# A change to a kernel

A Trainium2 kernel in raw Bass. Each change is traced through the code before it is run; then its result is given, and at the end why.

## The inputs

From the reference program:

~~~python
kernel_name = 'mk_conv_attn_hybrid_d2_conv_nhwc128_a3e8ec'
~~~

The reference program's inputs, by name, type and shape:

~~~text
x: float32 [8, 56, 56, 128]
L0_conv_w_in: float32 [128, 128]
L0_conv_b_in: float32 [128]
L0_conv_dw_w: float32 [128, 1, 3, 3]
L0_conv_dw_b: float32 [128]
L0_conv_bn_g: float32 [128]
L0_conv_bn_b: float32 [128]
L0_conv_bn_m: float32 [128]
L0_conv_bn_v: float32 [128]
L0_conv_w_off: float32 [128, 72]
L0_conv_b_off: float32 [72]
L0_conv_w_msk: float32 [128, 36]
L0_conv_b_msk: float32 [36]
L0_conv_w_out: float32 [128, 128]
L0_conv_b_out: float32 [128]
L0_conv_ln1_g: float32 [128]
L0_conv_ln1_b: float32 [128]
L0_conv_w_fc1: float32 [128, 512]
L0_conv_b_fc1: float32 [512]
L0_conv_w_fc2: float32 [512, 128]
L0_conv_b_fc2: float32 [128]
L0_conv_ln2_g: float32 [128]
L0_conv_ln2_b: float32 [128]
L0_conv_gamma1: float32 [128]
L0_conv_gamma2: float32 [128]
L1_attn_Wq: float32 [128, 128]
L1_attn_Wk: float32 [128, 128]
L1_attn_Wv: float32 [128, 128]
L1_ffn_router_w: float32 [128, 8]
L1_ffn_router_b: float32 [8]
L1_ffn_expert_w: float32 [8, 128, 128]
L1_ffn_expert_b: float32 [8, 128]
~~~

## The kernel

This version passes the check below. Parts that the changes do not touch are left out, as marked.

~~~python
from contextlib import ExitStack
import concourse.bass as bass
from concourse import mybir
F32 = mybir.dt.float32
I32 = mybir.dt.int32
U32 = mybir.dt.uint32
ALU = mybir.AluOpType
ACT = mybir.ActivationFunctionType
AX = mybir.AxisListType
C = 128
IMG = 56
PAD = IMG + 2
TOK = IMG * IMG
ROWS = 8
CH = ROWS * IMG
NJ = IMG // ROWS
TT = 112
NT = CH // TT
G = 4
CG = C // G
P9 = 9
GP = G * P9
CORNERS = 4
POS = IMG + 1
BLK = 7
SLOTS2 = 7
CONV_AFTER = 2
PARTS = ((0, 4), (4, BLK))
TABLES = 3
LEAD = 8
FIRST = 1
PRIMED = 16
RING = 4
HID = 4 * C
NH = HID // C
NE = 8
NEG = -1.0e30
PT_BANKS = (6, 3)
FC1_BANKS = (6, 3)
K_BANK = 6
ROUTE_BANK = 3
# ... lines 42 to 48 stand in the diff
VALID = DY - 1
NB = (POS + 2 * VALID - 1) // (2 * VALID)
# ... lines 51 to 57 stand in the diff
        self.eng, self.sem, self.n = eng, sem, 0
    def did(self, ins):
        ins.then_inc(self.sem, 1)
        self.n += 1
        return ins
    def wait(self):
        self.eng.wait_ge(self.sem, self.n)
    def restart(self):
        self.wait()
        self.eng.sem_clear(self.sem)
        self.n = 0
def per_parity(j):
    return (NJ + 1) // 2 if j % 2 == 0 else NJ // 2
def build(nc, x, w, consts, out):
    N = x.shape[0]
    NTOK = N * TOK
    TILES = NTOK // 128
    SLOTS = TILES // BLK
    PAIR_TILES = 2 * TOK // 128
    PAIRS = N // 2
    CHUNKS = N * NJ
    assert N % 2 == 0 and PAIRS >= 3 and TILES % RING == 0 and TILES == PAIRS * SLOTS2 * BLK
    table = nc.dram_tensor("column_table", (TABLES * POS * G * PAD, 2 * CG), F32).ap()
# ... lines 81 to 83 left out
    row_d = nc.dram_tensor("dense_rows", (N * NJ, DENSE, ROWS_KEPT, CH), F32).ap()
    ctx = ExitStack()
    def sb(name, shape, dt=F32):
        return ctx.enter_context(nc.sbuf_tensor(name, shape, dt))
    def sem(name):
        return ctx.enter_context(nc.semaphore(name))
    with ctx:
        bank = [ctx.enter_context(nc.psum_tensor(f"bank{i}", [128, 512], F32)) for i in range(8)]
# ... lines 92 to 97 left out
        w_fc2 = sb("w_fc2", [C, NH, C])
        b_fc1 = sb("b_fc1", [C, NH])
# ... lines 100 to 110 left out
        ln_a = sb("ln_a", [128, 2, C])
        ln_c = sb("ln_c", [128, 2, C])
        b_rt = sb("b_rt", [TT, NE])
        b_om = sb("b_om", [TT, 3 * GP])
        grid = sb("grid", [TT, 2, NT, GP])
        gidx = sb("gidx", [TT, NT * GP])
        ioff = sb("ioff", [TT, N])
        causal = sb("causal", [TT, CH])
        lower = sb("lower", [TT, NE * NE])
        xin = sb("xin", [TT, 2, NT, C])
        xpad = sb("xpad", [C, PAD, PAD])
        xflat = sb("xflat", [C, 2, CH])
        proj = sb("proj", [TT, 2, NT, C])
        hT = sb("hT", [C, 2, CH])
        idx_s = sb("idx_s", [TT, NT * GP], U32)
        wts_s = sb("wts_s", [TT, NT * GP * CORNERS])
        dcol = sb("dcol", [128, NB + 2])
        w_out4 = sb("w_out4", [128, C])
        stripes = sb("stripes", [2 * PAD, NB, DY * CG])
        drow = sb("drow", [TT, DENSE, ROWS_KEPT, NT])
        dtmp = sb("dtmp", [TT, 4, DENSE, NT])
        dint = sb("dint", [TT, DENSE, NT], I32)
# ... lines 133 to 141 stand in the diff
        x0 = ring[0:TT].rearrange("p r e c -> p (r e c)")[:, 0:NJ * NT * C]\
            .rearrange("p (j t c) -> p j t c", j=NJ, c=C)
        proj0 = ring[0:TT].rearrange("p r e c -> p (r e c)")[:, NJ * NT * C:2 * NJ * NT * C]\
            .rearrange("p (j t c) -> p j t c", j=NJ, c=C)
        idx_r = sb("idx_r", [128, RING, GP], U32)
        wts_r = sb("wts_r", [128, RING, GP * CORNERS])
        y = sb("y", [128, 2, C])
        yT = sb("yT", [128, 128])
        z = sb("z", [128, BLK, C])
        x1 = sb("x1", [128, BLK, C])
        st = sb("st", [128, BLK, 6])
        mv = sb("mv", [128, BLK, 2])
        nwt = sb("nwt", [128, 6, BLK])
        seed = sb("seed", [128, BLK], I32)
        tin = sb("tin", [TT, 2, NT, C])
        xn = sb("xn", [TT, NT, C])
        xnT = sb("xnT", [C, CH])
        qT = sb("qT", [C, CH])
        kT = sb("kT", [C, NJ, CH])
        v = sb("v", [TT, NJ * NT, C])
        cmax = sb("cmax", [TT, NJ])
        nmax = sb("nmax", [TT, 1])
        rsum = sb("rsum", [TT, 2, NJ])
        rinv = sb("rinv", [TT, 2])
        pT = sb("pT", [TT, 2, NT, TT])
        t1 = sb("t1", [TT, NT, C])
        lg = sb("lg", [TT, NT, NE])
        cmp1, cmp2 = (pT[:, k].rearrange("p t k -> p (t k)")[:, 0:NT * NE * NE]
                      .rearrange("p (t a b) -> p t a b", t=NT, a=NE) for k in range(2))
        rank = sb("rank", [TT, NT * NE])
        gate = sb("gate", [TT, NT, NE])
        sred = sb("sred", [TT, 3, NT])
# ... lines 174 to 179 stand in the diff
            arena[0:TT, 2 * ng * k:2 * ng * (k + 1)].rearrange("p (a e) -> p a e", a=2) for k in range(5))
        rnd = arena[0:TT, 10 * ng:12 * ng].bitcast(I32).rearrange("p (a e) -> p a e", a=2)
        spot = arena[0:TT, 12 * ng:13 * ng]
        msk = arena[0:TT, 13 * ng:14 * ng]
        mred = arena[0:TT, 14 * ng:14 * ng + 3 * NT * G].rearrange("p (a e) -> p a e", a=3)
        hid = arena[:, 0:NH * 512].rearrange("p (m n) -> p m n", m=NH)
        x1T = arena[:, NH * 512:NH * 512 + BLK * 128]
        gamma = z[:, 0:2, :]
        x1s = arena[:, NH * 512 + BLK * 128:NH * 512 + 2 * BLK * 128].rearrange("p (k c) -> p k c", k=BLK)
        picked = arena[0:TT, 14 * ng + 3 * NT * G:].rearrange("p (b e c) -> p b e c", b=2, c=C)
        wts_p = bank[WTS_BANK][:, 0:GP * CORNERS]
        zeros = v[0:PAD, 0:2, :].rearrange("p g d -> p (g d)")
        cst_in = sem("cst_in")
        border_out = sem("border_out")
        x_in = [sem(f"x_in{i}") for i in range(2)]
        table_out = [sem(f"table_out{i}") for i in range(2)]
        iw_out = [sem(f"iw_out{i}") for i in range(2)]
        iw_in = sem("iw_in")
        passed = sem("passed")
        table_zeroed = sem("table_zeroed")
        x0_in = [sem(f"x0_in{j}") for j in range(NJ)]
        ident_in = sem("ident_in")
        w_in_in = sem("w_in_in")
        b_in_in = sem("b_in_in")
        cols_in = sem("cols_in")
        w_om_in = sem("w_om_in")
        b_om_in = sem("b_om_in")
        gathered = [sem(f"gathered{i}") for i in range(RING)]
        xb_in = [sem(f"xb_in{i}") for i in range(2)]
        tok_out = [sem(f"tok_out{i}") for i in range(2)]
        tok_in = [sem(f"tok_in{i}") for i in range(2)]
        o_out = sem("o_out")
        d_rows_out = sem("d_rows_out")
        d_rows_in = sem("d_rows_in")
# ... lines 214 to 280 left out
        dve_steps = sem("dve_steps")
# ... lines 282 to 284 left out
        table_v = table.rearrange("(n y g x) (b d) -> n y g x b d", n=TABLES, y=POS, g=G, x=PAD, b=2)
        table_r = table.rearrange("(n y g x) d -> n y g x d", n=TABLES, y=POS, g=G, x=PAD)
# ... lines 287 to 292 left out
        x_slot = x_tok.rearrange("(s k p) c -> s p k c", k=BLK, p=128)
        tok_slot = tok_d.rearrange("(s k p) c -> s p k c", k=BLK, p=128)
# ... lines 295 to 298 left out
        def zero_borders(eng, n, count):
# ... lines 300 to 302 left out
            for x_ in (0, PAD - 1):
# ... lines 304 to 316 left out
        def follows(k):
            return k % BLK not in (k0 for k0, _ in PARTS)
# ... lines 319 to 324 left out
        def keys(j, c, q):
            return (q + 1) * TT if c == j else CH
# ... lines 327 to 338 left out
        def timeline(eng, first_image, tile, attention, experts_front, mlp, dense):
            def attended(p, a):
                return 2 * p + a // NJ, a % NJ
            def slots(p):
                fixed = isinstance(p, int)
                for n in range(SLOTS2):
# ... lines 345 to 348 left out
                    for h, (k0, k1) in enumerate(PARTS):
                        att = not (fixed and p == 0 and n == 0 and h == 0)
                        i, j = attended(p, 2 * n - 1 + h)
                        now, then = (
# ... lines 353 to 362 left out
                        if att:
                            attention(i, j, h, s, (p, fronts[h]), first, second, extra, now)
                        else:
                            tile(*first)
                            dense(now)
                            tile(*second)
                            tile(*extra)
                        experts_front((i, j) if att else None, (p, fronts[h]) if live[h] else None, third,
                                      2 * s + h, g if att else 0, now)
                        if last:
                            tile(p, n, k1 - 1)
# ... lines 374 to 386 left out
        def _(sp):
# ... lines 388 to 421 left out
            def load_stripes(i):
# ... lines 423 to 425 left out
                sp.wait_ge(d_kept, FIRST + DENSE * i * NJ)
                sp.sem_inc(passed, 1)
                for b in range(2):
                    n = (STRIPES - b + 1) // 2
                    for pair in range(2):
                        y0 = VALID * b + 2 * pair
                        sp.dma_start(stripes[b * PAD:(b + 1) * PAD, 0:n, pair * 2 * CG:(pair + 1) * 2 * CG],
                                     table_r[i % TABLES, y0:y0 + 2 * VALID * (n - 1) + 1:2 * VALID, G - 1]
                                     .rearrange("k x d -> x k d")).then_inc(d_stripes_in, 16)
            def load_rows(i, j, gd, fronts):
                p, f = fronts_done(fronts)
                sp.wait_ge(d_kept, FIRST + DENSE * gd)
# ... lines 438 to 442 left out
                sp.wait_ge(d_rows_out, gd * 16 + 16)
                sp.sem_inc(passed, 1)
                for k in range(DENSE):
                    sp.dma_start(rows[k].rearrange("p a n -> p (a n)"),
                                 row_d[gd, k, 0:2].rearrange("a n -> (a n)").partition_broadcast(2 * PAD))\
                        .then_inc(d_rows_in, 16)
                    for dy in range(DY):
                        sp.dma_start(row_wts[k][dy * CG:(dy + 1) * CG], row_d[gd, k, 2 + dy].partition_broadcast(CG))\
                            .then_inc(d_rows_in, 16)
            def dense(now):
                load_rows(*dense_chunk(*now), (0, LEAD))
# ... lines 454 to 469 left out
            def load_residual(s, half):
                k0, k1 = PARTS[half]
                sp.dma_start(x1[:, k0:k1, :], x_slot[s, :, k0:k1]).then_inc(xb_in[half], 16)
# ... lines 473 to 503 left out
            def tile(p, n, k):
                t = n * BLK + k + RING
# ... lines 506 to 515 left out
            def attention(i, j, h, s, fronts, first, second, extra, now):
# ... lines 517 to 522 left out
            def mlp(s, n, half, last, fronts, n_att, then):
                k0, k1 = PARTS[half]
                if then:
                    i, j, gd = dense_chunk(*then)
                    if j == 0:
                        load_stripes(i)
                    load_rows(i, j, gd, fronts)
                sp.wait_ge(x2_made, FIRST + 2 * s + half + 1)
                sp.sem_inc(passed, 1)
                sp.dma_start(tok_slot[s, :, k0:k1], z[:, k0:k1, :]).then_inc(tok_out[half], 16)
# ... lines 533 to 540 left out
            def experts_front(unit, ahead, third, s, n_att, now):
# ... lines 542 to 553 left out
        def _(pool):
            def const(dst, src):
                pool.dma_start(dst, src).then_inc(cst_in, 16)
# ... lines 557 to 601 left out
            for n in range(TABLES):
                with pool.Fori(ends[n - 1] if n else 0, ends[n]) as q:
                    fill_ring(q, table[0:(n + 1) * POS * G * PAD])
# ... lines 605 to 607 left out
        def _(act):
# ... lines 609 to 618 left out
            def tile(p, n, k):
                if follows(k):
                    turned_tile(p * PAIR_TILES + n * BLK + k - 1)
# ... lines 622 to 624 left out
            def keep_weights(p, n, k):
                t = p * PAIR_TILES + n * BLK + k
# ... lines 627 to 635 left out
            def mlp(s, n, half, last, fronts, n_att, then):
                k0, k1 = PARTS[half]
                cols_ = (k1 - k0) * 128
                turned_tile(s * BLK + k1 - 1)
                act.wait_ge(x1_turned, FIRST + s * 2 + half + 1)
                act.activation(x1T[:, 0:cols_], bank[half][:, 0:cols_], ACT.Copy).then_inc(x1T_kept, 1)
                act.wait_ge(fc2_made, FIRST + s * 2 + half)
                for c in range(NH):
                    act.wait_ge(fc1_made, FIRST + s * (2 * NH) + half * NH + c + 1)
                    act.activation(hid[:, c, 0:cols_], bank[FC1_BANKS[c % 2]][:, 0:cols_], ACT.Gelu,
                                   bias=b_fc1[:, c:c + 1]).then_inc(hid_kept, 1)
            def hats(gd, stage):
                sample, pair = stage // (NB // 2), stage % (NB // 2)
                if pair == 0:
                    act.wait_ge(d_placed, FIRST + DENSE * gd + sample + 1)
                for k in (2 * pair, 2 * pair + 1):
                    if stage:
                        act.wait_ge(d_summed, FIRST + (DENSE * gd + sample) * NB + k - 1)
                    act.activation(hat[k % 2], place[sample], ACT.Abs, bias=dcol[0:2 * PAD, k:k + 1]).then_inc(d_distance, 1)
                act.wait_ge(d_distance, FIRST + DENSE * gd * NB + 2 * stage + 2)
                act.activation(hats2, hats2, ACT.Relu, bias=dcol[0:2 * PAD, NB:NB + 1], scale=-1.0)\
                    .then_inc(d_hat_made, 1)
            def dense(now):
                for stage in range(STAGES):
                    hats(dense_chunk(*now)[2], stage)
            def attention(i, j, h, s, fronts, first, second, extra, now):
                g = i * NJ + j
                gd = dense_chunk(*now)[2] if now else 0
                if now:
                    for stage in range(EARLY):
                        hats(gd, stage)
                act.wait_ge(xn_turned, FIRST + g + 1)
                act.activation(xnT[:, :], bank[XN_BANK][:, 0:CH], ACT.Copy).then_inc(xnT_kept, 1)
                act.wait_ge(qkv_made, FIRST + g * 3 + 1)
                act.activation(qT[:, :], bank[1][:, 0:CH], ACT.Copy, scale=float(C) ** -0.5).then_inc(qkv_kept, 1)
                act.wait_ge(qkv_made, FIRST + g * 3 + 2)
                if j == 0:
                    act.wait_ge(pv_made, FIRST + units(i, 0, 0))
                act.activation(kT[:, j], bank[K_BANK][:, 0:CH], ACT.Copy).then_inc(qkv_kept, 1)
                act.wait_ge(qkv_made, FIRST + g * 3 + 3)
                act.activation(v[:, NT * j:NT * (j + 1), :],
                               bank[3][0:TT, :].rearrange("p (t c) -> p t c", t=NT), ACT.Copy)\
                    .then_inc(qkv_kept, 1)
                if first:
                    tile(*first)
# ... lines 681 to 687 stand in the diff
                        act.wait_ge(t1_made, FIRST + qg - 1)
                    def exponentials(c):
                        n = keys(j, c, q)
                        act.activation(S[:, c, 0:n], S[:, c, 0:n], ACT.Exp, bias=nmax[:, 0:1],
                                       accum_out=rsum[:, q % 2, c:c + 1]).then_inc(p_made, 1)
                    for c in range(min(2, j + 1)):
                        exponentials(c)
                    for c in range(j + 1):
                        if c % 2 == 0:
                            act.wait_ge(p_turned, FIRST + u0 + c + 1)
                            act.wait_ge(pv_made, FIRST + u0 + max(c - 1, 0))
                            n = keys(j, c, q)
                            act.activation(pT[:, 0, 0:n // TT],
# ... lines 701 to 708 stand in the diff
                        tile(*extra)
            def keep_turned(i, c):
                act.wait_ge(f_turned, FIRST + i * NJ + c + 1)
                act.activation(xpad[:, 1 + ROWS * c:1 + ROWS * (c + 1), 1:1 + IMG],
                               bank[1][:, 0:CH].rearrange("c (h w) -> c h w", w=IMG), ACT.Copy)\
                    .then_inc(f_padded, 1)
                act.wait_ge(f_projected, FIRST + i * NJ + max(c - 1, 0))
                act.activation(xflat[:, c % 2].rearrange("c (t r w) -> c r t w", t=NT, w=IMG),
                               bank[1][:, 0:CH].rearrange("c (r t w) -> c r t w", t=NT, w=IMG), ACT.Copy)\
                    .then_inc(f_flat, 1)
            def first_image():
                for c in range(NJ):
                    keep_turned(0, c)
                    if c == CONV_AFTER:
                        hidden(0, 0)
                    if c == NJ - 2:
                        mask_exponentials(0, 0)
                act.wait_ge(consts_made, 3)
            def hidden(fi, fj):
                act.wait_ge(f_convolved, FIRST + fi * NJ + fj + 1)
                act.wait_ge(f_logits, FIRST + fi * NJ + max(fj - 1, 0))
                act.activation(hT[:, fj % 2], bank[1][:, 0:CH], ACT.Gelu,
# ... lines 731 to 734 left out
            def experts_front(unit, ahead, third, s, n_att, now):
                if ahead:
                    p, f = ahead
                    fi, fj = 2 * p + f // NJ, f % NJ
                    if not (isinstance(p, int) and p == 0 and f < LEAD):
                        act.wait_ge(d_kept, FIRST + DENSE * (p * (2 * NJ) + f - LEAD + 2))
# ... lines 741 to 745 left out
                if unit:
# ... lines 747 to 749 left out
                    act.activation(xnT[:, :], bank[0][:, 0:CH], ACT.Copy).then_inc(xmT_kept, 1)
# ... lines 751 to 754 left out
                if unit:
# ... lines 756 to 758 left out
                    for m in range(2 * NT):
                        t, half = m // 2, m % 2
                        if m == 2:
                            act.wait_ge(gate_turned, FIRST + g + 1)
                            act.activation(gT[:, :], bank[0][0:NE, 0:CH], ACT.Copy).then_inc(gT_kept, 1)
# ... lines 764 to 766 left out
                        for e in range(4):
                            ins = act.activation(
                                picked[:, t % 2, 4 * half + e], bank[EXPERT_BANKS[m % 3]][0:TT, e * C:(e + 1) * C],
                                ACT.Copy, scale=gate[:, t, 4 * half + e:4 * half + e + 1])
                        ins.then_inc(picked_made, 1)
            timeline(act, first_image, tile, attention, experts_front, mlp, dense)
        @block.vector
        def _(dve):
# ... lines 775 to 802 left out
            def layer_norm(src, dst, n, p, eps):
# ... lines 804 to 810 left out
                for k in range(n - 1):
                    step.did(dve.tensor_scalar(dst[:, k, :], src[:, k, :], mv[0:p, k, 0:1], r[:, k:k + 1],
                                               ALU.subtract, ALU.mult))
                return dve.tensor_scalar(dst[:, n - 1, :], src[:, n - 1, :], mv[0:p, n - 1, 0:1], r[:, n - 1:n],
                                         ALU.subtract, ALU.mult)
            for edge in (0, PAD - 1):
# ... lines 817 to 852 left out
            def keep_z(s, k):
                t = s * BLK + k
                for half, (k0, k1) in enumerate(PARTS):
                    if k == k0:
# ... lines 857 to 859 left out
            def multiply(p, n, k):
                t = p * PAIR_TILES + n * BLK + k
                r = t % RING
                dve.wait_ge(tile_ready, t + 2)
                dve.wait_ge(y_turned, FIRST + t - (1 if k % BLK else 0))
# ... lines 865 to 870 left out
            def sum_up(p, n, k):
                t = p * PAIR_TILES + n * BLK + k
                dve.wait_ge(weighted, FIRST + t + 1)
                dve.sem_inc(dve_passed, 1)
                step.restart()
                products = ring[:, bass.ds(t % RING, 1)].rearrange("p o e c -> p (o e) c")
                whole = (G - 1) * P9 * CORNERS
                step.did(dve.tensor_reduce(
                    y[:, k % BLK % 2, 0:(G - 1) * CG].rearrange("p (g c) -> p g c", g=G - 1),
                    products[:, 0:whole].rearrange("p (g e) c -> p g c e", g=G - 1), AX.X, ALU.add))
                dve.tensor_reduce(
                    y[:, k % BLK % 2, (G - 1) * CG:], products[:, whole:].rearrange("p e c -> p c e"), AX.X, ALU.add)\
                    .then_inc(y_made, 1)
                if follows(k):
                    keep_z(p * SLOTS2 + n, k - 1)
                step.wait()
                dve.wait_ge(y_made, FIRST + t + 1)
                dve.sem_inc(ring_free, 1)
            def tile(p, n, k):
                multiply(p, n, k)
                sum_up(p, n, k)
            def mlp(s, n, half, last, fronts, n_att, then):
                k0, k1 = PARTS[half]
                nk = k1 - k0
                def shifted(k_):
                    return dve.tensor_tensor(x1s[:, k0:k1, :], x1[:, k0:k1, :],
                                             ln_c[:, k_].unsqueeze(1).broadcast_to([128, nk, C]), ALU.add)
                def normed_and_added(dst, k_):
                    for k in range(k0, k1):
                        step.did(dve.bn_stats(st[:, k, :], z[:, k, :]))
                    step.wait()
                    for k in range(k0, k1):
                        step.did(dve.bn_aggr(mv[:, k, :], st[:, k, :]))
                    step.wait()
                    for k in range(k0, k1):
                        step.did(dve.scalar_tensor_tensor(z[:, k, :], z[:, k, :], mv[:, k, 0:1], ln_a[:, k_],
                                                          ALU.subtract, ALU.mult))
                    r = rsqrt(mv[:, k0:k1, 1], nk, 128, 1e-5, nwt)
                    for k in range(k0, k1):
                        ins = dve.scalar_tensor_tensor(dst[:, k, :], z[:, k, :], r[:, k - k0:k - k0 + 1], x1s[:, k, :],
                                                       ALU.mult, ALU.add)
                        if k < k1 - 1:
                            step.did(ins)
                    return ins
                dve.wait_ge(xb_in[half], s * 16 + 16)
                step.did(shifted(0))
                keep_z(s, k1 - 1)
                dve.wait_ge(z_kept, FIRST + s * BLK + k1)
                normed_and_added(x1, 0).then_inc(x1_made, 1)
                dve.wait_ge(x1_made, FIRST + s * 2 + half + 1)
                step.did(shifted(1))
                dve.wait_ge(fc2_made, FIRST + s * 2 + half + 1)
                dve.tensor_tensor(z[:, k0:k1, :],
                                  bank[4 + half][:, 0:nk * C].rearrange("p (k c) -> p k c", c=C),
                                  b_fc2[:, :].unsqueeze(1).broadcast_to([128, nk, C]), ALU.add)\
                    .then_inc(m_kept, 1)
                dve.wait_ge(m_kept, FIRST + s * 2 + half + 1)
                normed_and_added(z, 1).then_inc(x2_made, 1)
                step.restart()
            def set_places(gd):
                dve.wait_ge(d_rows_in, (gd + 1) * (16 * DENSE * (1 + DY)))
                for k in range(DENSE):
                    step.did(dve.tensor_scalar(rows[k][:, 0], rows[k][:, 0], dcol[0:2 * PAD, NB + 1:NB + 2], 1.0,
                                               ALU.subtract, ALU.min))
                step.wait()
                for k in range(DENSE):
                    dve.scalar_tensor_tensor(place[k], rows[k][:, 0], -1.0, rows[k][:, 1], ALU.max, ALU.add)\
                        .then_inc(d_placed, 1)
            def keep_part(p, f, sample):
                gd = dense_chunk(p, f)[2]
                dve.wait_ge(d_summed, FIRST + (DENSE * gd + sample + 1) * NB)
                if sample == 0:
                    if not (isinstance(p, int) and p == 0 and f < 2):
                        dve.wait_ge(z_made, FIRST + p * PAIR_TILES + (f - 2) // 2 * BLK + (BLK if f % 2 else PARTS[0][1]))
                    dve.tensor_tensor(part[:, f % 2], bank[0][:, 0:CH], row_wts[0], ALU.mult).then_inc(d_kept, 1)
                else:
                    dve.wait_ge(d_kept, FIRST + DENSE * gd + sample)
                    step.did(dve.tensor_tensor(row_wts[sample], bank[0][:, 0:CH], row_wts[sample], ALU.mult))
                    step.wait()
                    dve.tensor_tensor(part[:, f % 2], part[:, f % 2], row_wts[sample], ALU.add).then_inc(d_kept, 1)
            def dense(now):
                set_places(dense_chunk(*now)[2])
                for k in range(DENSE):
                    keep_part(*now, k)
            def attention(i, j, h, s, fronts, first, second, extra, now):
# ... lines 956 to 959 left out
                if now:
                    set_places(dense_chunk(*now)[2])
# ... lines 962 to 967 left out
                def chunk_max(q, c):
                    u0 = units(i, j, q)
                    if c < j:
                        dve.wait_ge(s_made, FIRST + u0 + c + 1)
                        dve.wait_ge(p_turned, FIRST + (units(i, j, q - 1) + c + 1 if q else u0))
                        dve.tensor_scalar(S[:, c], bank[4 + c % 2][0:TT, 0:CH], 1.0, None, ALU.mult, ALU.max,
# ... lines 974 to 981 left out
                        dve.wait_ge(s_masked, FIRST + g * NT + q + 1)
                        step.did(dve.tensor_reduce(cmax[:, j:j + 1], S[:, j, 0:n], AX.X, ALU.max))
                def row_max(q):
                    step.wait()
                    dve.wait_ge(s_copied, FIRST + units_below(i, j, q) + j)
                    dve.wait_ge(p_made, FIRST + units(i, j, q))
                    dve.tensor_reduce(nmax[:, 0:1], cmax[:, 0:j + 1], AX.X, ALU.max, negate=True)\
                        .then_inc(max_made, 1)
                    dve.wait_ge(max_made, FIRST + g * NT + q + 1)
                for c in range(j + 1):
                    chunk_max(0, c)
                row_max(0)
                for q in range(NT):
                    u0 = units(i, j, q)
                    for c in range(j + 1):
                        if c % 2:
                            dve.wait_ge(p_turned, FIRST + u0 + c + 1)
                            dve.wait_ge(pv_made, FIRST + u0 + c - 1)
                            n = keys(j, c, q)
                            dve.tensor_copy(pT[:, 1, 0:n // TT],
                                            bank[3][0:TT, 0:n].rearrange("p (t k) -> p t k", k=TT))\
# ... lines 1003 to 1010 stand in the diff
                    step.did(dve.tensor_reduce(rinv[:, 0:1], rsum[:, q % 2, 0:j + 1], AX.X, ALU.add))
                    step.wait()
                    step.did(dve.reciprocal(rinv[:, 1:2], rinv[:, 0:1]))
                    step.wait()
                    dve.wait_ge(pv_made, FIRST + u0 + j + 1)
                    dve.scalar_tensor_tensor(t1[:, q, :], bank[1][0:TT, 0:C], rinv[:, 1:2], tin[:, buf, q, :],
                                             ALU.mult, ALU.add).then_inc(t1_made, 1)
                    if second and q == 0:
                        multiply(*second)
                    if second and q == 1:
                        sum_up(*second)
                    if extra and q == 2:
                        multiply(*extra)
                    if extra and q == 3:
                        sum_up(*extra)
                step.restart()
            def keep_projected(i, c):
                dve.wait_ge(f_projected, FIRST + i * NJ + c + 1)
                target = proj[:, c % 2]
                if isinstance(i, int) and i == 0:
                    target = proj0[:, c]
# ... lines 1032 to 1047 left out
            def front_positions(i, j):
# ... lines 1049 to 1075 left out
                step.did(dve.scalar_tensor_tensor(spot, low[:, 1], float(G * PAD), low[:, 0], ALU.mult, ALU.add))
# ... lines 1077 to 1107 left out
            def dense_rows(i, j):
# ... lines 1109 to 1132 left out
                for k in range(DENSE):
# ... lines 1134 to 1162 left out
                step.did(dve.scalar_tensor_tensor(
                    gate[:, :, :].rearrange("p t e -> p (t e)"), rank[:, :], 2.0,
                    lg[:, :, :].rearrange("p t e -> p (t e)"), ALU.is_lt, ALU.mult))
                step.wait()
                step.did(dve.tensor_reduce(sred[:, 1], gate[:, :, :], AX.X, ALU.add))
                step.wait()
                step.did(dve.reciprocal(sred[:, 2], sred[:, 1]))
                step.wait()
                dve.tensor_tensor(gate[:, :, :], gate[:, :, :],
                                  sred[:, 2].unsqueeze(2).broadcast_to([TT, NT, NE]), ALU.mult)\
                    .then_inc(gate_made, 1)
            def add_experts(g):
                dve.wait_ge(experts_summed, FIRST + g * NT + NT)
                dve.tensor_tensor(o[:, :, :], bank[ROUTE_BANK][0:TT, :].rearrange("p (t c) -> p t c", t=NT),
                                  t1[:, :, :], ALU.add).then_inc(experts_read, 1)
                dve.wait_ge(experts_read, FIRST + g + 1)
                dve.sem_inc(o_made, 1)
            def experts_front(unit, ahead, third, s, n_att, now):
                if unit:
                    i, j = unit
                    g = i * NJ + j
                    dve.wait_ge(t1_made, FIRST + g * NT + NT)
# ... lines 1185 to 1191 stand in the diff
                if third:
                    multiply(*third)
                if ahead:
                    for c in turned_in(fi, fj):
                        keep_projected(fi, c)
                    front_positions(fi, fj)
                if unit:
                    route(g)
                if third:
                    sum_up(*third)
                if ahead:
                    front_weights(fi, fj)
                if unit:
                    add_experts(g)
                step.restart()
            timeline(dve, first_image, tile, attention, experts_front, mlp, dense)
        @block.tensor
        def _(pe):
            primed(pe, (f_turned, f_projected, f_convolved, f_logits, y_turned, z_made, x1_turned, fc1_made,
                        fc2_made, xn_turned, qkv_made, s_made, p_turned, pv_made, xm_turned, route_made,
                        gate_turned, experts_made, experts_summed, d_summed))
            def banks_left(fronts, n_mlp, n_att):
# ... lines 1214 to 1221 left out
            def sum_columns(i, gd, stage):
                sample, pair = stage // (NB // 2), stage % (NB // 2)
                if stage == 0:
                    pe.wait_ge(d_stripes_in, (i + 1) * 64)
                elif pair == 0:
                    pe.wait_ge(d_kept, FIRST + DENSE * gd + sample)
                pe.wait_ge(d_hat_made, FIRST + gd * STAGES + stage + 1)
                for k in (2 * pair, 2 * pair + 1):
                    high = min(STRIPES - 2 * k, 2) * PAD
                    pe.matmul(bank[0][:, 0:CH], stripes[0:high, k, :], hat[k % 2][0:high],
                              start=(k == 0), stop=(k == NB - 1)).then_inc(d_summed, 1)
            def dense(now):
                i, _, gd = dense_chunk(*now)
                for stage in range(STAGES):
                    sum_columns(i, gd, stage)
                pe.wait_ge(d_kept, FIRST + DENSE * (gd + 1))
            def project(s, k):
                t = s * BLK + k
# ... lines 1240 to 1243 left out
                pe.wait_ge(d_kept, FIRST + DENSE * (2 * s + (1 if k < PARTS[0][1] - 1 else 2)))
                pe.matmul(bank[7][:, 128:128 + C], yT[:, :], w_out[:, :], start=True, stop=False)
                p0 = k * 128
                if p0 // CH == (p0 + 127) // CH:
                    ins = pe.matmul(bank[7][:, 128:128 + C], part[:, p0 // CH, p0 % CH:p0 % CH + 128], w_out4[:, :],
                                    start=False, stop=True)
                else:
                    pe.matmul(bank[7][0:CH - p0, 128:128 + C], part[:, 0, p0:CH], w_out4[:, :], start=False, stop=True)
                    ins = pe.matmul(bank[7][CH - p0:128, 128:128 + C], part[:, 1, 0:128 - (CH - p0)], w_out4[:, :],
                                    start=False, stop=True)
                ins.then_inc(z_made, 1)
            def mlp(s, n, half, last, fronts, n_att, then):
                k0, k1 = PARTS[half]
                cols_ = (k1 - k0) * 128
                project(s, k1 - 1)
                banks_left(fronts, s * 2 + half, n_att)
                pe.wait_ge(x1_made, FIRST + s * 2 + half + 1)
                for k in range(k0, k1):
                    ins = pe.transpose(bank[half][:, (k - k0) * 128:(k - k0 + 1) * 128], x1[:, k, :], ident[:, :])
                ins.then_inc(x1_turned, 1)
                pe.wait_ge(x1T_kept, FIRST + s * 2 + half + 1)
                for c in range(NH):
                    pe.wait_ge(hid_kept, FIRST + s * (2 * NH) + max(half * NH + c - 1, 0))
                    pe.matmul(bank[FC1_BANKS[c % 2]][:, 0:cols_], w_fc1[:, c * C:(c + 1) * C], x1T[:, 0:cols_],
                              start=True, stop=True).then_inc(fc1_made, 1)
                pe.wait_ge(hid_kept, FIRST + s * (2 * NH) + (half + 1) * NH)
                for k in range(k0, k1):
                    for c in range(NH):
                        ins = pe.matmul(bank[4 + half][:, (k - k0) * C:(k - k0 + 1) * C],
                                        hid[:, c, (k - k0) * 128:(k - k0 + 1) * 128], w_fc2[:, c, :],
                                        start=(c == 0), stop=(c == NH - 1))
                ins.then_inc(fc2_made, 1)
            def attention(i, j, h, s, fronts, first, second, extra, now):
                g = i * NJ + j
                if now:
                    di, _, gd = dense_chunk(*now)
                banks_left(fronts, s * 2 + h, g)
                if now:
                    for stage in range(EARLY):
                        sum_columns(di, gd, stage)
                pe.wait_ge(xn_made, FIRST + g + 1)
                for t in range(NT):
                    ins = pe.transpose(bank[XN_BANK][:, t * TT:(t + 1) * TT], xn[:, t, :], ident[0:TT, 0:TT])
                ins.then_inc(xn_turned, 1)
                pe.wait_ge(xnT_kept, FIRST + g + 1)
                pe.matmul(bank[1][:, 0:CH], wq[:, :], xnT[:, :], start=True, stop=True).then_inc(qkv_made, 1)
                pe.matmul(bank[K_BANK][:, 0:CH], wk[:, :], xnT[:, :], start=True, stop=True).then_inc(qkv_made, 1)
                for t in range(NT):
                    ins = pe.matmul(bank[3][0:TT, t * C:(t + 1) * C], xnT[:, t * TT:(t + 1) * TT], wv[:, :],
                                    start=True, stop=True)
                ins.then_inc(qkv_made, 1)
# ... lines 1295 to 1297 left out
                    if c < 2:
                        pe.wait_ge(s_masked, FIRST + g * NT + q)
                    if j:
                        pe.wait_ge(s_copied, FIRST + units_below(i, j, q) + max(c - 1, 0))
                    pe.matmul(bank[4 + c % 2][0:TT, 0:keys(j, c, q)], qT[:, q * TT:(q + 1) * TT],
                              kT[:, c, 0:keys(j, c, q)],
                              start=True, stop=True).then_inc(s_made, 1)
                def turn(q, c):
                    pe.wait_ge(p_made, FIRST + units(i, j, q) + c + 1)
                    pe.wait_ge(pT_kept[c % 2], FIRST + units_of(c % 2, i, j, q) + c // 2)
                    for t in range(keys(j, c, q) // TT):
                        ins = pe.transpose(bank[PT_BANKS[c % 2]][0:TT, t * TT:(t + 1) * TT],
                                           S[:, c, t * TT:(t + 1) * TT], ident[0:TT, 0:TT])
                    ins.then_inc(p_turned, 1)
                for c in range(min(2, j + 1)):
                    scores(0, c)
                if first:
                    tile(*first)
                for c in range(2, j + 1):
                    scores(0, c)
                for q in range(NT):
                    turn(q, 0)
# ... lines 1320 to 1326 stand in the diff
                            if q + 1 < NT:
                                scores(q + 1, c + 1)
                        pe.wait_ge(pT_kept[c % 2], FIRST + units_of(c % 2, i, j, q) + c // 2 + 1)
                        if c == 0:
                            pe.wait_ge(t1_made, FIRST + g * NT + q)
                        nt = keys(j, c, q) // TT
                        for t in range(nt):
# ... lines 1334 to 1341 stand in the diff
                        tile(*extra)
            def turn_x(i, c):
                if isinstance(i, int) and i == 0:
                    source = x0[:, c]
                    pe.wait_ge(x0_in[c], 16)
                else:
                    source = xin[:, c % 2]
                    pe.wait_ge(x_in[c % 2], ((i - 1) * per_parity(c) + c // 2) * 16 + 16)
                pe.wait_ge(f_flat, FIRST + i * NJ + c)
                for t in range(NT):
                    ins = pe.transpose(bank[1][:, t * TT:(t + 1) * TT], source[:, t, :], ident[0:TT, 0:TT])
                ins.then_inc(f_turned, 1)
            def project_x(i, c):
                pe.wait_ge(f_flat, FIRST + i * NJ + c + 1)
                first = isinstance(i, int) and i == 0
                pe.wait_ge(f_proj_kept, FIRST + i * NJ + (max(c - 1, 0) if first else c))
                for t in range(NT):
                    ins = pe.matmul(bank[proj_bank(i, c)][0:TT, t * C:(t + 1) * C], xflat[:, c % 2, t * TT:(t + 1) * TT],
                                    w_in[:, :], start=True, stop=True)
                ins.then_inc(f_projected, 1)
            def first_image():
                pe.wait_ge(ident_in, 16)
# ... lines 1364 to 1378 left out
            def convolve(fi, fj):
                for k in range(P9):
                    dy, dx = k // 3, k % 3
                    ins = pe.matmul(bank[1][:, 0:CH], diag[:, k, :],
                                    xpad[:, ROWS * fj + dy:ROWS * fj + dy + ROWS, dx:dx + IMG],
                                    start=(k == 0), stop=(k == P9 - 1))
                ins.then_inc(f_convolved, 1)
            def find_logits(fi, fj):
                pe.wait_ge(f_hidden, FIRST + fi * NJ + fj + 1)
                for t in range(NT):
                    ins = pe.matmul(bank[0][0:TT, t * C:t * C + 3 * GP], hT[:, fj % 2, t * TT:(t + 1) * TT],
                                    w_om[:, :], start=True, stop=True)
                ins.then_inc(f_logits, 1)
            def experts_front(unit, ahead, third, s, n_att, now):
# ... lines 1393 to 1411 left out
                if unit:
                    pe.wait_ge(xm_made, FIRST + g + 1)
                    pe.wait_ge(d_kept, FIRST + DENSE * dense_done(s + 2))
                    if ahead:
                        pe.wait_ge(f_logits_read, FIRST + fi * NJ + fj)
                    for t in range(NT):
                        ins = pe.transpose(bank[0][:, t * TT:(t + 1) * TT], xn[:, t, :], ident[0:TT, 0:TT])
                    ins.then_inc(xm_turned, 1)
# ... lines 1420 to 1432 left out
                for t in range(NT):
                    ins = pe.matmul(bank[ROUTE_BANK][0:TT, t * NE:(t + 1) * NE], xnT[:, t * TT:(t + 1) * TT], w_rt[:, :],
                                    start=True, stop=True)
                ins.then_inc(route_made, 1)
# ... lines 1437 to 1445 left out
                for t in range(NT):
                    ins = pe.transpose(bank[0][0:NE, t * TT:(t + 1) * TT], gate[:, t, :], ident[0:TT, 0:TT])
                ins.then_inc(gate_turned, 1)
# ... lines 1449 to 1452 left out
                def sum_experts(t):
# ... lines 1454 to 1456 left out
                    for e in range(NE):
                        ins = pe.matmul(total, ident[0:TT, 0:TT], picked[:, t % 2, e], start=False, stop=(e == NE - 1))
                    ins.then_inc(experts_summed, 1)
# ... lines 1460 to 1473 left out
def shape_constants(n_images):
# ... lines 1475 to 1480 left out
    gidx = np.tile((e // P9 * PAD).astype(np.float32), (TT, NT))
    ioff = np.tile((np.arange(n_images) % TABLES * POS * G * PAD).astype(np.float32), (TT, 1))
    causal = np.where(np.arange(CH)[None, :] <= p[:, None] + 3 * TT, 0.0, NEG).astype(np.float32)
    row = np.arange(128)
    dense = np.ones((128, NB + 2), np.float32)
    dense[:, 0:NB] = -APART * (2 * np.arange(NB)[None, :] + row[:, None] // PAD)
    dense[:, NB + 1] = row % PAD
# ... lines 1488 to 1512 left out
~~~

## The check

Each version is built for the chip and then run in the instruction-level simulator with its race detector on. The run must end, and the outputs must be finite and agree with the reference within bounds. A version can fail by a data race, a semaphore race, a deadlock, NaN or inf, wrong values, a read of memory that it has not written, or a refusal by the build. The simulator fills memory that was never written with NaN and refuses most reads of bytes that still belong to an earlier tile.

## Change 1, to the kernel above

~~~diff
--- before.py
+++ after.py
@@ -42,7 +42,7 @@
 WTS_BANK = 2
 EXPERT_BANKS = (4, 5, 6)
 MAGIC = 1597463007.0 - 2.0 ** 22 - 2.0 ** 30
-DENSE = 2
+DENSE = 3
 FETCHED = GP - DENSE
 XN_BANK = 5
 DY = 4
@@ -51,7 +51,7 @@
 STRIPES = (POS + VALID - 1) // VALID
 APART = 2.5
 ROWS_KEPT = 2 + DY
-EARLY = 2
+EARLY = 3
 STAGES = DENSE * (NB // 2)
 class Steps:
     def __init__(self, eng, sem):
@@ -133,9 +133,7 @@
         part = sb("part", [128, 2, CH])
         rows_b = sb("rows_b", [2 * PAD, 2, CH])
         wts_b = sb("wts_b", [128, CH])
-        rows = (xflat[0:2 * PAD], rows_b[:, :, :])
-        place = (hT[0:2 * PAD, 1], rows_b[:, 0])
-        row_wts = (hT[:, 0], wts_b[:, :])
+        wts_c = sb("wts_c", [128, CH])
         hats2 = xflat[0:2 * PAD].rearrange("p a n -> p (a n)")
         hat = (xflat[0:2 * PAD, 0], xflat[0:2 * PAD, 1])
         ring = sb("ring", [128, RING, FETCHED * CORNERS, CG])
@@ -174,6 +172,10 @@
         gT = qT[0:NE]
         o = xn
         arena = sb("arena", [128, 14 * NT * GP + 3 * NT * G + 2 * NE * C])
+        rows_c = arena[0:2 * PAD, NJ * CH:(NJ + 2) * CH].rearrange("p (a n) -> p a n", a=2)
+        rows = (xflat[0:2 * PAD], rows_b[:, :, :], rows_c)
+        place = (hT[0:2 * PAD, 1], rows_b[:, 0], rows_c[:, 0])
+        row_wts = (hT[:, 0], wts_b[:, :], wts_c[:, :])
         S = arena[0:TT, 0:NJ * CH].rearrange("p (c n) -> p c n", c=NJ)
         ng = NT * GP
         pos, above, low, frac, my = (
@@ -681,7 +683,7 @@
                 for q in range(NT):
                     u0, e0, qg = units(i, j, q), units_of(0, i, j, q), g * NT + q
                     if now:
-                        hats(gd, EARLY + 2 * q)
+                        hats(gd, EARLY + 3 * q)
                     act.wait_ge(max_made, FIRST + qg + 1)
                     act.wait_ge(s_copied, FIRST + units_below(i, j, q) + j)
                     if q >= 2:
@@ -701,8 +703,10 @@
                                            bank[6][0:TT, 0:n].rearrange("p (t k) -> p t k", k=TT), ACT.Copy).then_inc(pT_kept[0], 1)
                         if c + 2 <= j:
                             exponentials(c + 2)
-                        if now and c == j // 2:
-                            hats(gd, EARLY + 2 * q + 1)
+                        if now and c == j // 3:
+                            hats(gd, EARLY + 3 * q + 1)
+                        if now and c == 2 * j // 3:
+                            hats(gd, EARLY + 3 * q + 2)
                     if q == 1 and second:
                         tile(*second)
                     if q == 3 and extra:
@@ -1003,8 +1007,10 @@
                                 .then_inc(pT_kept[1], 1)
                         if q + 1 < NT:
                             chunk_max(q + 1, c)
-                        if now and q == 1 and c == 0:
+                        if now and q == 0 and c == j // 3:
                             keep_part(*now, 0)
+                        if now and q == 2 and c == 0:
+                            keep_part(*now, 1)
                     if q + 1 < NT:
                         row_max(q + 1)
                     dve.wait_ge(p_made, FIRST + u0 + j + 1)
@@ -1185,7 +1191,7 @@
                     dve.wait_ge(xn_turned, FIRST + g + 1)
                     layer_norm(t1, xn, NT, TT, 1e-5).then_inc(xm_made, 1)
                     if now:
-                        keep_part(*now, 1)
+                        keep_part(*now, 2)
                 if ahead:
                     p, f = ahead
                     fi, fj = 2 * p + f // NJ, f % NJ
@@ -1320,7 +1326,7 @@
                     if q + 1 < NT:
                         scores(q + 1, 0)
                     if now:
-                        sum_columns(di, gd, EARLY + 2 * q)
+                        sum_columns(di, gd, EARLY + 3 * q)
                     for c in range(j + 1):
                         if c < j:
                             turn(q, c + 1)
@@ -1334,8 +1340,10 @@
                             ins = pe.matmul(bank[1][0:TT, 0:C], pT[:, c % 2, t], v[:, NT * c + t],
                                             start=(c == 0 and t == 0), stop=(c == j and t == nt - 1))
                         ins.then_inc(pv_made, 1)
-                        if now and c == j // 2:
-                            sum_columns(di, gd, EARLY + 2 * q + 1)
+                        if now and c == j // 3:
+                            sum_columns(di, gd, EARLY + 3 * q + 1)
+                        if now and c == 2 * j // 3:
+                            sum_columns(di, gd, EARLY + 3 * q + 2)
                     if q == 1 and second:
                         tile(*second)
                     if q == 3 and extra:
~~~

### Trace

1. The diff, hunk by hunk.
 - `DENSE` goes from 2 to 3, so `FETCHED` goes from 34 to 33. This reaches `ring`, `drow`, `dtmp`, `dint`, `row_d` and every `d_kept`, `d_placed`, `d_rows_in` count.
 - `EARLY` goes from 2 to 3, and `STAGES` from 10 to 15 (NB = 62 // 6 = 10).
 - The old `rows`/`place`/`row_wts` pairs are removed, and `wts_c` [128, 448] is added.
 - `rows_c = arena[0:116, 3136:4032]` is added, with triples for `rows`, `place` and `row_wts`.
 - ACT: `hats` goes to three stages per q.
 - DVE: `keep_part` 0 at q = 0, c = j//3; `keep_part` 1 at q = 2, c = 0; `keep_part` 2 in `experts_front`.
 - PE: `sum_columns` goes to three stages per q, at bank 0.

2. Stage cover. EARLY gives 0, 1, 2. Then q = 0 gives 3, 4, 5; q = 1 gives 6, 7, 8; q = 2 gives 9, 10, 11; q = 3 gives 12, 13, 14. All 15 appear once on both ACT and PE, in the same order. `c == j // 3` and `c == 2 * j // 3` each hit exactly once for every j in 0..6, and at j = 0 or 1 both hit c = 0 in the right order.

3. Does PE hang at stage 5? It has sample 1, pair 0, and waits `d_kept >= FIRST + DENSE*gd + 1`, at q = 0, c = 2j//3. The increment comes from `keep_part(*now, 0)` on DVE at q = 0, c = j//3. That waits `d_summed` for ten matmuls, the last of stage 4, which PE issues at c = j//3. Before it, DVE runs `chunk_max(1, c)`, which needs `scores(1, c)`; PE issues `scores(q + 1, 0)` at the head of q and `scores(q + 1, c + 1)` inside trip c, so it is already out. At j = 0, PE issues stage 4, then blocks on stage 5 while DVE needs only stage 4. At j = 6, stage 4 is at c = 2 and stage 5 at c = 4. No cycle arises.

4. Stage 10 (sample 2) is issued by PE at q = 2, c = j//3 and waits for `d_kept` + 2. DVE keeps sample 1 at q = 2, c = 0, after stage 9, which PE issues at the head of q = 2, before any trip c. Closed. Sample 2 ends with stage 14 at q = 3, and `keep_part(*now, 2)` sits in `experts_front`. PE's bank 0 transposes there wait on `DENSE * dense_done(s + 2)`; the body of `dense_done` is left out.

5. Does the earlier `keep_part` 0 wait on a `z_made` that is not yet due? Project of slot s needs chunk 2s for k < 3 and chunk 2s + 1 from k = 3. That places chunk 2s + 1 in half 0 of slot s and chunk 2s + 2 in half 1. For f = 2s + 1 the count is (s - 1)·7 + 7, reached by `project` in the mlp of the previous half. For f = 2s + 2 it is s·7 + 4, also reached one mlp earlier. The move to q = 0 is harmless.

6. Hat buffers. `hats` waits `d_summed` up to k - 1 before reusing `hat[k % 2]`. At stage 5, k = 0, the count is NB - 1 = 9 for sample 0, which is matmul 8, the last user of hat 0. The rule carries across samples. `d_placed` per sample is met by the loop of three in `set_places`.

7. Space. `wts_c` adds 1792 bytes; `ring` loses 4·4·32·4 = 2048. `drow` adds 6·4·4 = 96, `dtmp` 64, `dint` 16. The net is -80 bytes. `rows_c` ends at column 4032, and the arena has 2016 + 48 + 2048 = 4112. The access is in bounds. `products[:, whole:]` has 132 - 108 = 24 corners, legal.

8. Who else owns arena columns 3136:4032? `S` is 0:3136, disjoint. `hid` is 0:2048 and `x1T` 2048:2944, disjoint. `x1s` is 2944:3840, an overlap of 704 columns. `picked` begins at 2064 and runs to 4112, an overlap over the whole of `rows_c`.

9. `picked` first. It is written by ACT in `experts_front`, after attention. The last reader of `place[2]` is `hats` stage 14 on ACT in q = 3, and PE's sums and DVE's `keep_part` 2 read `hat` and `wts_c`, not `rows_c`. The other side, the next load against PE's reads of `picked`, depends on SP's `experts_front` lines, which are left out. That one stays open.

10. `x1s` next. In the DVE mlp: `step.did(shifted(0))` writes `x1s[:, k0:k1]` after `xb_in`; `normed_and_added(x1, 0)` reads it; `shifted(1)` writes it again; `normed_and_added(z, 1)` reads it and increments `x2_made`. Half 0 uses columns 2944:3456, half 1 uses 3456:3840. Each shares columns with `rows_c`: 320 and 384.

11. When does SP write `rows_c`? In SP's mlp: `if then: ... load_rows(i, j, gd, fronts)`, and only afterwards `sp.wait_ge(x2_made, FIRST + 2 * s + half + 1)`. So the DMA for the next chunk is issued without this half's `x2_made`. The printed waits in `load_rows` are `d_kept >= FIRST + DENSE * gd`, `d_rows_out`, and five unseen lines. `d_kept` for the previous chunk comes from `keep_part` 2, which DVE runs in `experts_front`, ahead of `shifted(0)`. `d_rows_out` concerns rows made LEAD - 2 chunks earlier. Neither is raised by anything after the `x1s` reads.

12. Could another order close it? DVE waits for `d_rows_in` only in `set_places`, in the following attention or dense, after mlp. So DVE's mlp writes are not held behind the DMA either. In the old code the targets were `xflat`, `hT`, `rows_b` and `wts_b`, none shared with `x1s`, so the old waits had no need to cover mlp; lines 438 to 442 are unseen and not altered. The Trainium skill's SBUF page says DMA and engines use separate ports, so nothing in hardware serialises them; only a semaphore would.

13. Effect. The row DMA to partitions 0..115 lands while DVE writes or reads `x1s`. Either the residual is replaced by positions, or `shifted(1)` overwrites loaded rows. This occurs on each mlp half whose `then` is set. The detector needs only the missing order.

14. Weighing. The stage schedule, counts and space hold. The fault is the alias `rows_c` against `x1s`: `load_rows` precedes the `x2_made` wait in SP's mlp. Wrong values would also follow, but the unordered access is met first. The forecast is a data race, with the unseen lines of `load_rows` the only doubt.

Verdict before the run: it fails with a data race (chance of passing: 9 in 100).

### Result

The version failed with a data race.

~~~text
RaceCondition: Single-core race (core 0)
WRITE(arena) without proper synchronization with prior op READ(arena) which is DVE instruction #463, but this WRITE is only synchronized with DVE instructions through #437. The current op is SDMA packets on HWDGE queue of SP (qSPDynamicHW) engines 0,1,2,3 (#147 on engine 0).
Prior Instruction I-19940 : DVE TensorScalarPtr out=[dt.float32@x1_set+128:[[896, 128], [1, 128]]] in=[dt.float32@z_set+128:[[896, 128], [1, 128]], dt.float32@nwt_set+29:[[42, 128], [1, 1]], dt.float32@arena_set+3072:[[4112, 128], [1, 128]]] op0=AluOpType.mult reverse0=False op1=AluOpType.add reverse1=False apply_transpose=False is_tensor_scalar_addr=False is_scalar_tensor_tensor=True is_tensor_tensor_scan=False negate_second_output=False  update:S[dve_steps]++1
Current Instruction I-319 :  SP DMACopy out=[dt.float32@arena_set+3136:[[4112, 116], [1, 896]]] in=[dt.float32@dense_rows_set+21504:[[0, 116], [1, 896]]] queue=qSPDynamicHW mode=Copy oob_is_err=True cce_op=AluOpType.bypass single_packet=False ant_dge_precooked=True  update:S[d_rows_in]+=16
~~~

## Trying a fix

Steps 10 and 11 found this fault. DVE instruction #463 is `normed_and_added(x1, 0)` at k = 1, reading `arena` columns 3072:3200; SP's I-319 writes `rows_c`, 3136:4032. The load must follow this half's `x2_made`, which also orders it behind the `picked` reads left open in step 9.

~~~diff
--- before.py
+++ after.py
@@ -525,4 +525,7 @@
             def mlp(s, n, half, last, fronts, n_att, then):
                 k0, k1 = PARTS[half]
+                sp.wait_ge(x2_made, FIRST + 2 * s + half + 1)
+                sp.sem_inc(passed, 1)
+                sp.dma_start(tok_slot[s, :, k0:k1], z[:, k0:k1, :]).then_inc(tok_out[half], 16)
                 if then:
                     i, j, gd = dense_chunk(*then)
@@ -530,7 +533,4 @@
                         load_stripes(i)
                     load_rows(i, j, gd, fronts)
-                sp.wait_ge(x2_made, FIRST + 2 * s + half + 1)
-                sp.sem_inc(passed, 1)
-                sp.dma_start(tok_slot[s, :, k0:k1], z[:, k0:k1, :]).then_inc(tok_out[half], 16)
                 if not last:
                     load_residual(s + 1, half)
~~~

`x2_made` comes from DVE's last read of `x1s` in the half, and DVE has passed `experts_summed` by then, so both aliases of `rows_c` are idle. The printed `mlp` lines need nothing from the new load; DVE first waits for it in the next `set_places`, so no cycle appears. No count or space total changes. The risk left is a second fault in the new stage schedule or in left-out lines. Chance of passing: 77 in 100.

The patched version passed the check.

The run confirms that the reordered `mlp` passes the check; the patched version was not run on a chip. The patch cures the fault with a real semaphore order. It gives up the overlap of the next rows and stripes with this half's `mlp` up to `x2_made`, and all of change 1 stays. Of the printed targets only `rows_c` needs that order: its copy alone could move behind the wait (not run). That the left-out lines of `mlp` and `load_rows` allow the move was assumed beforehand.

## Why change 1 failed

When an engine and a DMA issued from another engine's queue access the same bytes and one of them writes, only semaphores order them. The message reports that this order is missing; the Trainium skill's overview page says that the engines run in parallel and synchronise only through semaphores. Before change 1 the load could stand ahead of the `x2_made` wait because every row target lay outside `arena`. A chip would be exposed too: rows could replace the residual, or `shifted(1)` could overwrite rows before `set_places` (not run).

The trace in hindsight. The forecast was right, and by the true cause. Steps 8, 10 and 11 decided it, and they hold.

Step 4 rested on the left-out `dense_done`, step 9 on SP's left-out `experts_front`, and steps 11 and 12 on the unseen lines of `load_rows`. The failing run settles the last doubt: those lines did not order this pair. The `picked` overlap of step 9 remains in the patched version, but a load issued from `mlp` now follows `x2_made`. DVE raises that after `add_experts` has waited for `experts_summed`, so PE's reads of `picked` in the preceding `experts_front` are done.

To carry over. When a DMA target moves into a shared arena, list every alias over its columns, and for each ask whether the DMA's issuing queue waits, directly or through other semaphores, for that alias's last read and write before the transfer, and whether the alias is written again before the data is consumed.
